# A change to a kernel

A Trainium2 kernel in raw Bass. Each change is traced through the code before it is run; then its result is given, and at the end why.

## The inputs

From the reference program:

~~~python
kernel_name = 'mk_seq_preln_d1_jaxref_r8_5d24b1'
~~~

The reference program's inputs, by name, type and shape:

~~~text
L0_attn_hidden_states: float32 [2, 1024, 128]
L0_attn_queries: float32 [128, 128]
L0_ffn_ln1_w: float32 [128]
L0_ffn_ln2_w: float32 [128]
L0_ffn_wqkv: float32 [192, 128]
L0_ffn_wo: float32 [128, 128]
L0_ffn_gate_w: float32 [8, 128]
L0_ffn_w13: float32 [8, 512, 128]
L0_ffn_w2: float32 [8, 128, 256]
~~~

## The kernel

This version passes the check below. Parts that the changes do not touch are left out, as marked.

~~~python
import concourse.bass as bass
from concourse import mybir
from contextlib import ExitStack
P = 128
B, S, HID = 2, 1024, 128
NH, NKV, HD = 16, 4, 8
REP = NH // NKV
E, FFN = 8, 256
EPS = 1e-5
T = S // P
C2 = 512
NC_ = S // C2
TC = C2 // P
NG = B * NKV
QK0, RQ0, K0, RK0, V0 = 0, 128, 256, 288, 320
WQK = 352
# ... lines 17 to 19 left out
PERIOD = """
    p0.0 s7.0.0 v10- v11- t1 p0.1 s4.0.1 s5.0.1 p1.0 s3.0.0 s6.1.1 p1.1 v0 s1.0.0 p2 s1.1.0 p3 s2.1.0
    s5.1.0 p4.0 v1 p4.1 s4.0.0 s7.0.1 p5.0 v2 v3 s6.0.1 p5.1 o1 p6.0 s3.1.0 s7.1.1 p6.1 v4 s6.0.0 p7.0
    v5 s4.1.1 p7.1 s0.1.0 s2.0.0 s6.1.0 p8.0 v6 s0.0.0 p8.1 o0 t0 p9.0 s5.1.1 p9.1 s7.1.0 s4.1.0 p10 v7
    s5.0.0 p11 v8 v9
""".split()
FIRST = """
    s0.0.0 s0.1.0 s1.0.0 s1.1.0 s2.0.0 s2.1.0 s3.0.0 s3.1.0 t0 s4.0.0 s4.0.1 s4.1.0 s4.1.1 s5.0.0 s5.0.1
# ... lines 28 to 33 stand in the diff
        return kind, nos[0], nos[1] if len(nos) > 1 else 0, 1 if word[-1] == "-" else 0
    return ("e", (kind,) + nos)
def issued(n, e):
    if e[0] == "s" or e == ("t", 0):
        return n < NG
    first, end = {("t", 1): (1, NG + 1), ("o", 0): (1, NG + 1), ("o", 1): (2, NG + 2)}[e]
# ... lines 40 to 46 stand in the diff
        words = [t for t in words if t not in early or t[0] == "e"]
    words = [t for t in words if t[0] == "e" or 0 <= n - t[3] < NG]
    if n == NG:
# ... lines 50 to 56 stand in the diff
TAIL = min(k for k, x in enumerate(_ORDER) if x[0] == NG)
def idx(n, e):
    return _INDEX[n, e]
def slot_of(n, e):
    return 1 if n >= NG else idx(n, e) % 2
def scores(n, high):
    return [e for e in stream(n) if e[0] == "s" and (e[1] >= TC) == high]
NPB = 4 * REP
NTB = 3
# ... lines 66 to 71 stand in the diff
    return min(C2, P * (i + 1) - C2 * c)
def slot_cols(c, j):
    q0 = max(0, (j - TC * c) * P)
    return q0, C2 - q0
# ... lines 76 to 83 left out
def build_program(nc, x_in, queries, ln1, ln2, wqk, wo_t, gate_t, w13_t, w2_t,
                  cos_q, sin_q, cos_k, sin_k, out):
    F, FR, BF = mybir.dt.float32, mybir.dt.float32r, mybir.dt.bfloat16
    ALU, ACT, AX = mybir.AluOpType, mybir.ActivationFunctionType, mybir.AxisListType
    ctx = ExitStack()
    with ctx:
        def sb(name, shape, dt=F, scope=ctx):
            return scope.enter_context(nc.sbuf_tensor(name, shape, dt))
        def sem(name):
            return ctx.enter_context(nc.semaphore(name))
        q_scr = nc.dram_tensor("q_scr", [NG * REP, 3, HD, S], F, kind="Internal").ap()
# ... lines 95 to 99 left out
        w13h, w13l = sb("w13h", [P, E, 2 * FFN], FR), sb("w13l", [P, E, 2 * FFN], FR)
        w2h, w2l = sb("w2h", [P, E, 2, HID], FR), sb("w2l", [P, E, 2, HID], FR)
        qmat = sb("qmat", [P, HID])
        ln1c, ln2c = sb("ln1c", [P, 1]), sb("ln2c", [P, 1])
        wqk_sb = sb("wqk_sb", [P, WQK])
        wo_sb = sb("wo_sb", [P, HID])
        gate_sb = sb("gate_sb", [P, E])
        ident = sb("ident", [P, P])
# ... lines 108 to 110 left out
        tick = sb("tick", [P, 2])
        tri = sb("tri", [P, E, E])
        v_all = sb("v_all", [P, NG, T, 32])
        warm = sb("warm", [P, 1])
        m_half = sb("m_half", [P, T])
        stats = sb("stats", [P, B * T, 6])
        mv = sb("mv", [P, B * T, 2])
# ... lines 118 to 123 stand in the diff
        neg = sb("neg", [P, NC_, 2, 2, 2, TC])
        m_rows = [sb(f"m_rows{c}", [32, P]) for c in range(NC_)]
        o_sb = [sb(f"o_sb{c}", [P, C2]) for c in range(NC_)]
        o_rec = [sb(f"o_rec{c}", [P, TC, REP]) for c in range(NC_)]
# ... lines 128 to 135 left out
        w13r, w2r = sb("w13r", [P, E, 2 * FFN], F, s_ab), sb("w2r", [P, E, 2, HID], F, s_ab)
# ... lines 137 to 139 left out
        q_stk, k_stk = [stk[i][0] for i in range(NQ)], [stk[i][1] for i in range(NQ)]
        s_a = ExitStack()
        h_a, ht_a, g_sb, m_sb, q_hi, q_lo, k_hi, k_lo = [], [], [], [], [], [], [], []
        for b in range(B):
# ... lines 144 to 151 left out
            if b == 0:
                cq, sq = sb("cq", [P, S], F, s_a), sb("sq", [P, S], F, s_a)
                ck, sk = sb("ck", [64, C2], F, s_a), sb("sk", [64, C2], F, s_a)
                t_cos = [sb(f"t_cos{i}", [P, C2], F, s_a) for i in range(2)]
# ... lines 156 to 174 left out
        sp_ = [ctx.enter_context(nc.psum_tensor(f"sp{i}", [P, 2, C2], F)) for i in range(2)]
        tb = [ctx.enter_context(nc.psum_tensor(f"tb{i}", [P, C2], F)) for i in range(NTB)]
# ... lines 177 to 179 left out
        ld_x = [sem(f"ld_x{b}") for b in range(B)]
        ld_w = sem("ld_w")
        ld_rope = sem("ld_rope")
        ld_moe = sem("ld_moe")
        cst = sem("cst")
        pad = sem("pad")
        vq = sem("vq")
# ... lines 187 to 194 stand in the diff
        a_qk = [sem(f"a_qk{b}") for b in range(B)]
        a_v, a_vs = sem("a_v"), sem("a_vs")
        a_mul = sem("a_mul")
        a_sum = sem("a_sum")
        a_hi = sem("a_hi")
        a_lo = sem("a_lo")
# ... lines 201 to 207 stand in the diff
        n_hi = sem("n_hi")
        n_rc = sem("n_rc")
        ld_m = [[sem(f"ld_m{c}{i}") for i in range(2)] for c in range(NC_)]
        t_done = sem("t_done")
# ... lines 212 to 231 left out
        d_acc = sem("d_acc")
        st = sem("st")
        block = ctx.enter_context(nc.Block())
        out_v = out.rearrange("b (t p) d -> (b t) p d", p=P)
        x_v = x_in.rearrange("b (t p) d -> b p t d", p=P)
        K_DONE, Q_DONE, QK_DONE = 16 * 3 * NC_, 16 * 3 * NC_, 16 * (REP + 2)
        o_acc = o_bank
        XA = [(BK[0], BK[1], BK[2], BK[3]), (BK[4], BK[5], BK[6], BK[7])]
        BANKS_C = [(BK[0], BK[1]), (BK[3], BK[6])]
        A_BANKS, U_BANKS = (BK[0], BK[1]), (BK[4], BK[5])
        D_ACC, D_TR = BK[7], BK[2]
        C_AT = {"act": ((2, 13, 17), (4, 15, 19)),
                "dve": ((2, 2, 3, 3, 3, 4, 4, 6, 6, 7, 8, 8, 8, 8, 8, 8, 10, 10),
                        (6, 7, 8, 9, 10, 12, 13, 16, 17, 18, 20, 21, 22, 23, 24, 25, 28, 29)),
                "root": (3, 10), "pe": ((0, 2, 6, 7, 10), (3, 5, 14, 17, 27))}
        def stage_c(engine, steps, b, at):
            for i, f in enumerate(steps):
                if C_AT[engine][b][i] == at:
# ... lines 250 to 279 stand in the diff
                                 k_scr[:, HD * n:HD * (n + 1), :]).then_inc(ld_qk[n % NQ], 16)
            def load_q(n):
                for h in range(REP):
                    r0 = RW * (h % 2)
                    sp.dma_start(q_stk[n % NQ][r0:r0 + NROW, :, h // 2, :].bitcast(F),
                                 q_scr[REP * n + h].rearrange("t d (c n) -> (t d) c n", c=NC_)
                                 ).then_inc(ld_qk[n % NQ], 16)
            def load_m(n, c):
                sp.wait_ge(s_free, idx(n, ("t", 0)) + 1 if c == 0 else idx(n + 1, ("t", 1)) + 1)
                for half in range(2):
                    r0 = RW * half + M_ROW
                    sp.dma_start(
                        q_stk[n % NQ][r0:r0 + 2, c, :, :].bitcast(F).rearrange("p t (i n) -> p (t i) n", i=TC),
                        m_rows[c][16 * half:16 * (half + 1), :]).then_inc(ld_m[c][n % 2], 16)
            def period(n):
                load_m(n, 1)
                if 3 <= n + 2 < NG:
                    if n + 2 == NKV:
                        sp.wait_ge(scr_k[1], K_DONE)
                        sp.wait_ge(scr_q[1], Q_DONE)
                    sp.wait_ge(t_done, NU * n)
                    load_k(n + 2)
                    load_q(n + 2)
                if n + 1 < NG:
# ... lines 304 to 323 stand in the diff
                sp.wait_ge(c_gc, 2 * (b + 1))
                sp.dma_start(g_scr[:, S * b:S * (b + 1)], gate_wt[b][:, :]).then_inc(gw_st, 16)
                sp.wait_ge(gw_st, 16 * (b + 1))
            def chunk(ch, first=False):
                for e in range(E):
                    if not (first and e < 4):
                        sp.wait_ge(d_sw, 2 * E * ch + 2 * (e - 4) + 2)
                    sp.dma_start(wbc[e % 4][:, :], g_scr[e:e + 1, bass.ds(C2 * ch, C2)]
                                 .broadcast_to([P, C2])).then_inc(ld_b[e % 4], 16)
                    if e == 5 and not first:
                        result(ch - 1)
            def result(ch):
                sp.wait_ge(d_acc, ch + 1)
# ... lines 337 to 348 left out
        def _(pool):
# ... lines 350 to 358 left out
            pool.affine_select(out=ident[:, :], in_=ident[:, :], compare_op=ALU.not_equal, fill=1.0,
                               base=0, pattern=[[-1, P]], channel_multiplier=1).then_inc(cst, 1)
            for k in range(2):
                for half in range(2):
                    blk = pick_bf[k][:, RW * k:RW * (k + 1)]
                    pool.wait_ge(cst, 9 + 2 * k + half)
                    pool.affine_select(out=blk, in_=blk, compare_op=ALU.not_equal, fill=1.0, base=-RW * half,
                                       pattern=[[-1, RW]], channel_multiplier=1).then_inc(cst, 1)
            for half in range(2):
                blk = mask_bf[RW * half:RW * (half + 1), :]
                pool.wait_ge(cst, 13 + half)
                pool.affine_select(out=blk, in_=blk, compare_op=ALU.is_ge, fill=MASKED, base=0,
                                   pattern=[[-1, P]], channel_multiplier=1).then_inc(cst, 1)
            pool.wait_ge(cst, 15)
            pool.affine_select(out=tri[:, :, :], in_=tri[:, :, :], compare_op=ALU.is_gt, fill=0.0,
# ... lines 374 to 407 stand in the diff
                    for t in range(REP // some):
                        if n + MASK0[s] + t:
                            pool.wait_ge(k_done, NMASK * n + MASK0[s] + t)
                        pool.wait_ge(e_done, NU * n + UNIT0[s] + 2 * t + 2)
                        p0 = (REP * s + some * t) % NPB
                        blk = pt[:, p0:p0 + some, 0:P]
                        pool.tensor_tensor(tick[:, 1:2], tick[:, 0:1], tick[:, 0:1], ALU.mult)
                        pool.affine_select(out=blk, in_=blk, compare_op=ALU.is_ge, fill=0.0, base=0,
                                           pattern=[[0, some], [1, P]], channel_multiplier=-1).then_inc(k_done, 1)
                    if last and s == C_AT["root"][0]:
                        c_root(0)
            def c_root(b):
                pool.wait_ge(c_var, b + 1)
                r = rms[:, T * b:T * (b + 1)]
                pool.tensor_tensor(r, r, m_half[:, :], ALU.pow).then_inc(c_rms, 1)
            for n in range(NG):
                period(n, last=n == NG - 1)
            def chunk(ch, first=False):
                for m in range(2 * E):
# ... lines 427 to 429 left out
                    pool.tensor_tensor(gl[m % 4][:, :], gg[m % 2][:, :], gh[m % 4][:, :].bitcast(F),
                                       ALU.subtract).then_inc(d_lo, 1)
                    if first and m == C_AT["root"][1]:
                        c_root(1)
            chunk(0, first=True)
            with pool.Fori(1, B * NC_) as ch:
# ... lines 436 to 481 stand in the diff
                e0, e1 = i * E // 2, (i + 1) * E // 2
                act.copy(w13h[:, e0:e1, :], w13r[:, e0:e1, :]).then_inc(w_hi, 1)
            for sem_, count in ((scr_k[1], K_DONE), (scr_q[1], Q_DONE)):
                act.wait_ge(sem_, count)
            def o_copy(n, c):
# ... lines 487 to 489 left out
                act.copy(o_sb[c][:, :], o_acc[:, :]).then_inc(o_cp, 1)
            def c_ot(b, X):
                for c in range(NC_):
                    act.wait_ge(c_tr, 4 * b + c + 1)
                    act.copy(ot[b][:, C2 * c:C2 * (c + 1)], X[c]).then_inc(c_cp, 1)
            def c_h2t(b, X):
                for c in range(NC_):
                    cs = slice(S * b + C2 * c, S * b + C2 * (c + 1))
# ... lines 498 to 504 left out
            def unit(n, s, k):
# ... lines 506 to 512 left out
                src = tb[v % NTB][:, 0:w * len(heads)].rearrange("p (k n) -> p k n", k=len(heads))
                act.activation(pt[:, p0:p0 + 2 * len(heads) - 1:2, 0:w], src, ACT.Exp).then_inc(e_done, 1)
            def period(n, last=False):
                for item in work(n):
                    if item[0] == "p":
                        kind, s, part, back = item
                        unit(n, s, 2 * part)
                        unit(n, s, 2 * part + 1)
                        if last:
                            for k in (2 * s, 2 * s + 1) if NARROW[s] else (2 * s + part,):
                                stage_c("act", C_STEPS, 0, k)
                    elif item[0] == "v" and item[1] in (TC - 1, NS - 1):
                        o_copy(n - item[3], 0 if item[1] == TC - 1 else 1)
# ... lines 526 to 561 left out
            act.wait_ge(d_dn, 2 * E * B * NC_)
            finish()
        @block.vector
        def _(dve):
            steps = [0]
            def link(ins):
# ... lines 568 to 611 stand in the diff
                    rows_, direct, turned, cos, sin = 64, X[2][0:64, :], X[3][0:64, :], ck[:, :], sk[:, :]
                else:
                    cs = slice(C2 * (i - 1), C2 * i)
                    rows_, direct, turned, cos, sin = P, X[2 * i - 2], X[2 * i - 1], cq[:, cs], sq[:, cs]
                tc_, ts_ = t_cos[n % 2][0:rows_, :], t_sin[0:rows_, :]
                if n >= 2:
                    dve.wait_ge(a_lo, n - 1)
                dve.wait_ge(a_qk[b], i + 1)
                dve.tensor_tensor(tc_, direct, cos, ALU.mult)
# ... lines 621 to 630 stand in the diff
                dve.wait_ge(n_hi, 2 * n + c + 1)
                dve.scalar_tensor_tensor(neg[:, c, :, 1, :, :].bitcast(FR), src, -1.0, neg[:, c, :, 0, :, :],
                                         ALU.mult, ALU.subtract).then_inc(m_neg, 1)
            def element(n, e):
                what, no = e, idx(n, e)
                src = sp_[slot_of(n, e)]
                dve.wait_ge(s_ready, no + 1)
                if what[0] == "s":
                    i, t, c = what[1:]
                    dst = mx[:, i // TC, :, t, i % TC] if c == i // TC else mx2[:, :, t, i % TC]
                    dve.reduce_max(dst, src[:, :, 0:keys_of(i, c)], AX.X).then_inc(s_free, 1)
                    if e in (scores(n, False)[-1], scores(n, True)[-1]):
                        dve.wait_ge(s_free, no + 1)
                        if i >= TC:
                            dve.tensor_tensor(mx[:, 1, :, :, :], mx[:, 1, :, :, :], mx2[:, :, :, :],
                                              ALU.max).then_inc(mx_in, 1)
                            dve.wait_ge(mx_in, n + 1)
                        negate(n, i // TC)
                elif e == ("t", 0):
                    rows(n, 0, src)
                elif e == ("t", 1):
                    rows(n - 1, 1, src)
                elif e == ("o", 0):
                    o_norm(n - 1, 0, src[:, 0, :])
                else:
                    o_norm(n - 2, 1, src[:, 0, :])
            def rows(n, c, src):
                if n:
                    dve.wait_ge(ld_m[c][(n - 1) % 2], 32 * ((n - 1) // 2 + 1))
                dve.tensor_copy(m_rows[c][:, :], src[0:32, 0, 0:P]).then_inc(s_free, 1)
            def o_norm(n, c, bk):
                src = bk.rearrange("p (i h d) -> p i h d", i=TC, h=REP)
                dve.reciprocal(o_rec[c][:, :, :], src[:, :, :, HD]).then_inc(n_rc, 1)
                dve.wait_ge(n_rc, 2 * n + c + 1)
                dst = otok[:, TC * c:TC * (c + 1), n, :].rearrange("p i (h d) -> p i h d", h=REP)
                dve.tensor_tensor(dst, src[:, :, :, 0:HD],
                                  o_rec[c][:, :, :].unsqueeze(3).broadcast_to([P, TC, REP, HD]),
                                  ALU.mult).then_inc(s_free, 1)
            c_steps = [0]
            def c_link(ins):
                c_steps[0] += 1
                ins.then_inc(cv, 1)
                dve.wait_ge(cv, c_steps[0])
# ... lines 674 to 679 stand in the diff
            def c_stats(c):
                def step(b, X):
                    for i in range(TC * c, TC * (c + 1)):
# ... lines 683 to 685 left out
            def c_ms(b, X):
# ... lines 687 to 691 left out
                dve.scalar_tensor_tensor(r, mv2[:, :, 1], EPS, r, ALU.add, ALU.add).then_inc(c_var, 1)
# ... lines 693 to 707 left out
            def c_shift(b, X):
                dve.wait_ge(c_lg, b + 1)
                src = X[0][:, 0:T * E].rearrange("p (t e) -> p t e", t=T)
# ... lines 711 to 727 left out
            def c_top2(b, X):
# ... lines 729 to 731 left out
                dve.tensor_tensor(gate_w[:, bt[b], :], ex[:, :, :],
                                  r8[:, 1, :].unsqueeze(2).broadcast_to([P, T, E]), ALU.mult).then_inc(c_w, 1)
# ... lines 734 to 741 left out
            def period(n, last=False):
                for item in work(n):
                    if item[0] == "e":
                        element(n + 1, item[1])
# ... lines 746 to 753 stand in the diff
                xs = x[:, bass.ds(TC * ch, TC), :].rearrange("p t d -> p (t d)")
                ys = y[:, bass.ds(TC * ch, TC), :].rearrange("p t d -> p (t d)")
                dve.tensor_tensor(xs, xs, ys, ALU.add).then_inc(d_x, 1)
                dve.wait_ge(d_x, ch + 1)
                dve.wait_ge(d_tr, ch + 1)
                dve.tensor_tensor(xs, xs, D_TR, ALU.add).then_inc(d_acc, 1)
            def chunk(ch, first=False):
                for m in range(2 * E):
# ... lines 762 to 765 left out
                    dve.tensor_tensor(sw[m % 2][:, :], silu[m % 2][:, :], wbc[e % 4][:, :],
                                      ALU.mult).then_inc(d_sw, 1)
# ... lines 768 to 771 left out
                    dve.tensor_tensor(gg[m % 2][:, :], sw[m % 2][:, :], U_BANKS[m % 2],
                                      ALU.mult).then_inc(d_g, 1)
# ... lines 774 to 781 left out
            with dve.Fori(2, B * NC_) as ch:
                chunk(ch)
            sum_up(B * NC_ - 1)
# ... lines 785 to 822 stand in the diff
                                         ht_a[b][:, C2 * c:C2 * (c + 1)], start=True, stop=True)
                last.then_inc(a_qk[b], 1)
            def project_q(b, c):
                if c:
                    pe.wait_ge(a_mul, 3 * b + 1)
                for bk, w0 in ((XA[b][2 * c], QK0), (XA[b][2 * c + 1], RQ0)):
                    last = pe.matmul(bk, wqk_sb[:, w0:w0 + P], ht_a[b][:, C2 * c:C2 * (c + 1)],
                                     start=True, stop=True)
                last.then_inc(a_qk[b], 1)
            def project_v(b):
                pe.wait_ge(a_mul, 3 * b + 2)
                for i in range(T):
# ... lines 835 to 850 stand in the diff
                what, no = e, idx(n, e)
                dst = sp_[slot_of(n, e)]
                if n >= NG:
                    pe.wait_ge(s_free, no)
                elif no >= 2:
# ... lines 856 to 863 stand in the diff
                        last = pe.matmul(dst[:, k, 0:w], q_stk[n % NQ][rows_[k], i // TC, t, P * (i % TC):P * (i % TC + 1)],
                                         k_stk[n % NQ][rows_[k], C2 * c:C2 * c + w], start=True, stop=not diag)
                    if diag:
                        for part in range(2):
                            for k in range(2):
                                last = pe.matmul(dst[:, k, w - P + RW * part:w],
                                                 pick_bf[part][RW * k:RW * (k + 1), :],
                                                 mask_bf[RW * k:RW * (k + 1), 0:P - RW * part],
                                                 start=False, stop=part == 1)
                    last.then_inc(s_ready, 1)
                elif what[0] == "t":
                    g, c = (n, 0) if what[1] == 0 else (n - 1, 1)
                    pe.wait_ge(m_neg, 2 * g + c + 1)
                    pe.transpose(dst[0:32, 0, 0:P], neg[:, c, :, :, :, :].rearrange("p k s t i -> p (k s t i)"),
                                 ident[:, :]).then_inc(s_ready, 1)
                else:
                    g, c = (n - 1, 0) if what[1] == 0 else (n - 2, 1)
                    pe.wait_ge(o_cp, 2 * g + c + 1)
                    for i in range(TC):
                        last = pe.transpose(dst[:, 0, P * i:P * (i + 1)], o_sb[c][:, P * i:P * (i + 1)],
                                            ident[:, :])
                    last.then_inc(s_ready, 1)
            def units(n, s, part):
# ... lines 887 to 894 left out
                for x in range(len(HEADS[s][0])):
                    for k in range(2):
# ... lines 897 to 899 left out
                        rows_ = slice(RW * (h % 2), RW * (h % 2 + 1))
# ... lines 901 to 919 left out
            def c_attn(b, X):
# ... lines 921 to 923 left out
                for c in range(NC_):
                    for i in range(TC):
                        src = otok[:, TC * c + i, NKV * b:NKV * (b + 1), :].rearrange("p g d -> p (g d)")
# ... lines 927 to 958 left out
            def period(n, last=False):
                for item in work(n):
                    if item[0] == "e":
                        element(n + 1, item[1])
                    elif item[0] == "p":
                        units(max(n, 0), item[1], item[2])
                        if last and (NARROW[item[1]] or item[2] == 1):
# ... lines 966 to 976 stand in the diff
                e, f = m // 2, m % 2
                pe.wait_ge(d_hi, 2 * E * ch + m + 1)
                for w in (w2h, w2l):
                    pe.matmul(D_ACC, w[:, e, f, :], gh[m % 4][:, :], start=m == 0 and w is w2h,
# ... lines 981 to 1026 left out
def _rope_tables():
# ... lines 1028 to 1033 left out
    scale = np.float32(HD ** -0.5)
    cq, sq = np.tile(cos * scale, (NH, 1)), np.tile(sin * scale, (NH, 1))
# ... lines 1036 to 1071 left out
~~~

## The check

Each version is built for the chip and then run in the instruction-level simulator with its race detector on. The run must end, and the outputs must be finite and agree with the reference within bounds. A version can fail by a data race, a semaphore race, a deadlock, NaN or inf, wrong values, a read of memory that it has not written, or a refusal by the build. The simulator fills memory that was never written with NaN and refuses most reads of bytes that still belong to an earlier tile.

## Change 1, to the kernel above

~~~diff
--- before.py
+++ after.py
@@ -28,6 +28,7 @@
     p0.0 s5.1.0 p0.1 s5.1.1 p1.0 s6.0.0 p1.1 s6.0.1 p2 s6.1.0 v0 p3 s6.1.1 v1 s7.0.0 v2 s7.0.1 v3
     s7.1.0 s7.1.1
 """.split()
+HEAD = FIRST.index("t0") + 1
 def token(word):
     kind, nos = word[0], tuple(int(x) for x in word[1:].rstrip("-").split("."))
     if kind in "pv":
@@ -40,7 +41,7 @@
     return first <= n < end
 def work(n):
     if n < 0:
-        return [token(w) for w in FIRST]
+        return [token(w) for w in FIRST[HEAD:]]
     words = [token(w) for w in PERIOD]
     if n == 0:
         early = [token(w) for w in FIRST]
@@ -50,7 +51,7 @@
         return [t for t in words if t[0] == "v"]
     return [t for t in words if t[0] != "e" or issued(n + 1, t[1])]
 def stream(n):
-    words = work(n - 1) if n <= NG else [("e", ("o", 1))]
+    words = [token(w) for w in FIRST] if n == 0 else work(n - 1) if n <= NG else [("e", ("o", 1))]
     return [t[1] for t in words if t[0] == "e" and issued(n, t[1])]
 _ORDER = [(n, e) for n in range(NG + 2) for e in stream(n)]
 _INDEX = {x: k for k, x in enumerate(_ORDER)}
@@ -66,6 +67,7 @@
 NQ = 3
 N_CST = 18
 N_PAD = 2 * NQ
+N_LO = 12
 RW, NROW = 64, 3 * HD
 M_ROW = RW - 2
 def keys_of(i, c):
@@ -118,6 +120,7 @@
         var_t = sb("var_t", [P, B, 2, T])
         rstd = sb("rstd", [P, B, 2, T])
         rms = sb("rms", [P, B * T])
+        nb = sb("nb", [P, B, T])
         gate_w = sb("gate_w", [P, B * T, E])
         mx = sb("mx", [P, NC_, 2, 2, TC])
         mx2 = sb("mx2", [P, 2, 2, TC])
@@ -187,8 +190,9 @@
         a_var = sem("a_var")
         a_std = sem("a_std")
         a_h = sem("a_h")
-        a_tr = sem("a_tr")
-        a_ht = sem("a_ht")
+        a_nb = sem("a_nb")
+        a_tr, a_tr2 = sem("a_tr"), sem("a_tr2")
+        a_ht, a_ht2 = sem("a_ht"), sem("a_ht2")
         a_g, a_gs = sem("a_g"), sem("a_gs")
         a_m, a_ms = sem("a_m"), sem("a_ms")
         a_att, a_x1 = sem("a_att"), sem("a_x1")
@@ -201,7 +205,9 @@
         scr_q = [sem(f"scr_q{b}") for b in range(B)]
         scr_k = [sem(f"scr_k{b}") for b in range(B)]
         w_hi, w_lo = sem("w_hi"), sem("w_lo")
+        y_n = sem("y_n")
         ld_qk = [sem(f"ld_qk{i}") for i in range(NQ)]
+        ld_qh = sem("ld_qh")
         s_ready, s_free = sem("s_ready"), sem("s_free")
         mx_in = sem("mx_in")
         m_neg = sem("m_neg")
@@ -250,30 +256,39 @@
                     f(b, BANKS_C[b])
         @block.sync
         def _(sp):
-            sp.dma_start(x[:, 0:T, :], x_v[0]).then_inc(ld_x[0], 16)
-            for dst, src in ((qmat[:, :], queries), (ln1c[:, :], ln1), (ln2c[:, :], ln2),
-                             (wqk_sb[:, :], wqk), (wo_sb[:, :], wo_t), (gate_sb[:, :], gate_t)):
+            for b in range(B):
+                sp.dma_start(x[:, T * b:T * (b + 1), :], x_v[b]).then_inc(ld_x[b], 16)
+            for dst, src in ((qmat[:, :], queries), (ln1c[:, :], ln1), (wqk_sb[:, :], wqk),
+                             (ln2c[:, :], ln2), (wo_sb[:, :], wo_t), (gate_sb[:, :], gate_t)):
                 sp.dma_start(dst, src).then_inc(ld_w, 16)
-            sp.dma_start(x[:, T:2 * T, :], x_v[1]).then_inc(ld_x[1], 16)
-            for dst, src in ((cq, cos_q), (sq, sin_q), (ck, cos_k), (sk, sin_k)):
+            for dst, src in ((ck, cos_k), (sk, sin_k), (cq, cos_q), (sq, sin_q)):
                 sp.dma_start(dst[:, :], src).then_inc(ld_rope, 16)
             sp.dma_start(w13r[:, :, :], w13_t.rearrange("e h f -> h e f")).then_inc(ld_moe, 16)
             sp.dma_start(w2r[:, :, :, :],
                          w2_t.rearrange("e (t p) h -> p e t h", p=P)).then_inc(ld_moe, 16)
             def write_k(b):
+                rows_ = slice(NKV * HD * b, NKV * HD * (b + 1))
                 sp.wait_ge(a_hi, 3 * b + 1)
-                sp.wait_ge(a_lo, 3 * b + 1)
-                rows_ = slice(NKV * HD * b, NKV * HD * (b + 1))
-                for t, part in enumerate((k_hi[b], k_lo[b], k_hi[b])):
+                for t, part in ((0, k_hi[b]), (2, k_hi[b]), (1, k_lo[b])):
+                    if t == 1:
+                        sp.wait_ge(a_lo, 3 * b + 1)
                     for c in range(NC_):
                         sp.dma_start(k_scr[t, rows_, C2 * c:C2 * (c + 1)],
                                      part[32 * c:32 * (c + 1), :].bitcast(F)).then_inc(scr_k[b], 16)
             def write_q(b, c):
                 sp.wait_ge(a_hi, 3 * b + 2 + c)
-                sp.wait_ge(a_lo, 3 * b + 2 + c)
                 for t, part in enumerate((q_hi[b], q_hi[b], q_lo[b])):
+                    if t == 2:
+                        sp.wait_ge(a_lo, 3 * b + 2 + c)
                     sp.dma_start(q_scr[NKV * REP * b:NKV * REP * (b + 1), t, :, C2 * c:C2 * (c + 1)],
                                  part[:, C2 * c:C2 * (c + 1)].bitcast(F)).then_inc(scr_q[b], 16)
+            def load_half_q(c):
+                sp.wait_ge(scr_q[0], 16 * 3 * (c + 1))
+                for h in range(REP):
+                    r0 = RW * (h % 2)
+                    sp.dma_start(q_stk[0][r0:r0 + NROW, c, h // 2, :].bitcast(F),
+                                 q_scr[h, :, :, C2 * c:C2 * (c + 1)].rearrange("t d n -> (t d) n")
+                                 ).then_inc(ld_qh if c else ld_qk[0], 16)
             def load_k(n):
                 for half in range(2):
                     sp.dma_start(k_stk[n % NQ][RW * half:RW * half + NROW, :].bitcast(F),
@@ -304,20 +319,20 @@
                     load_m(n + 1, 0)
             write_k(0)
             write_q(0, 0)
-            write_q(0, 1)
-            sp.wait_ge(pad, N_PAD)
+            sp.wait_ge(pad, 2)
             sp.wait_ge(scr_k[0], K_DONE)
             load_k(0)
-            sp.wait_ge(scr_q[0], Q_DONE)
-            load_q(0)
+            load_half_q(0)
+            write_q(0, 1)
+            load_half_q(1)
+            for n in (1, 2):
+                sp.wait_ge(pad, 2 * (n + 1))
+                load_k(n)
+                load_q(n)
+            load_m(0, 0)
             write_k(1)
-            load_k(1)
-            load_q(1)
             write_q(1, 0)
-            load_k(2)
-            load_q(2)
             write_q(1, 1)
-            load_m(0, 0)
             for n in range(NG):
                 period(n)
             def gate_store(b):
@@ -374,34 +389,23 @@
                                base=0, pattern=[[1, E], [-1, E]], channel_multiplier=0).then_inc(cst, 1)
             pool.memset(v_all[:, :, :, HD:HD + 1], 1.0).then_inc(cst, 1)
             pool.memset(v_all[:, :, :, HD + 1:32], 0.0).then_inc(cst, 1)
-            for i in range(NQ):
-                pool.memset(q_stk[i][:, :, :, :].bitcast(F), 0.0).then_inc(pad, 1)
-                pool.memset(k_stk[i][:, :].bitcast(F), 1.0).then_inc(pad, 1)
-            pool.wait_ge(pad, N_PAD)
-            for n in range(3 * B):
-                b, i = n // 3, n % 3
-                t = t_cos[n % 2]
-                cs = slice(C2 * (i - 1), C2 * i)
-                if n:
-                    pool.wait_ge(a_lo, n)
-                pool.wait_ge(a_hi, n + 1)
-                if i == 0:
-                    pool.tensor_tensor(k_lo[b][:, :], t[0:64, :], k_hi[b][:, :].bitcast(F),
-                                       ALU.subtract).then_inc(a_lo, 1)
-                else:
-                    pool.tensor_tensor(q_lo[b][:, cs], t[:, :], q_hi[b][:, cs].bitcast(F),
-                                       ALU.subtract).then_inc(a_lo, 1)
-            pool.wait_ge(a_lo, 3 * B)
-            pool.wait_ge(w_hi, 1)
-            pool.tensor_tensor(w2l[:, :, :, :], w2r[:, :, :, :], w2h[:, :, :, :].bitcast(F),
-                               ALU.subtract).then_inc(w_lo, 1)
-            for i in range(2):
-                pool.wait_ge(w_hi, 2 + i)
-                e0, e1 = i * E // 2, (i + 1) * E // 2
-                pool.tensor_tensor(w13l[:, e0:e1, :], w13r[:, e0:e1, :],
-                                   w13h[:, e0:e1, :].bitcast(F), ALU.subtract).then_inc(w_lo, 1)
+            def aside(n):
+                e0, e1 = 2 * n, 2 * n + 2
+                pool.wait_ge(w_hi, 1)
+                pool.tensor_tensor(w2l[:, e0:e1, :, :], w2r[:, e0:e1, :, :], w2h[:, e0:e1, :, :].bitcast(F),
+                                   ALU.subtract).then_inc(w_lo, 1)
+                pool.wait_ge(w_hi, 2 + n // 2)
+                for e in (e0, e0 + 1):
+                    pool.tensor_tensor(w13l[:, e, :], w13r[:, e, :], w13h[:, e, :].bitcast(F),
+                                       ALU.subtract).then_inc(w_lo, 1)
+                pool.wait_ge(a_tr2, 2 * B)
+                for k in range(B * T * n // 4, B * T * (n + 1) // 4):
+                    pool.tensor_scalar(y[:, k, :], x[:, k, :], mv[:, k, 0:1],
+                                       rstd[:, k // T, 0, k % T:k % T + 1], ALU.subtract, ALU.mult).then_inc(y_n, 1)
             def period(n, last=False):
                 for s, (c, j) in enumerate(SLOTS):
+                    if s == TC and n < 4:
+                        aside(n)
                     if not DIAG[s]:
                         continue
                     some = REP if NARROW[s] else 2
@@ -436,46 +440,76 @@
                 chunk(ch)
         @block.scalar
         def _(act):
-            def copy_t(b, n, banks, scale=None):
+            def copy_t(b, c):
+                act.wait_ge(a_tr, 2 * b + c + 1)
+                act.copy(ht_a[b][:, C2 * c:C2 * (c + 1)], XA[b][1 + c]).then_inc(a_ht, 1)
+            def copy_t2(b):
                 for c in range(NC_):
-                    act.wait_ge(a_tr, 2 * n + c + 1)
-                    dst = ht_a[b][:, C2 * c:C2 * (c + 1)]
-                    if scale is None:
-                        act.copy(dst, banks[c]).then_inc(a_ht, 1)
-                    else:
-                        act.activation(dst, banks[c], ACT.Copy, scale=scale).then_inc(a_ht, 1)
+                    act.wait_ge(a_tr2, 2 * b + c + 1)
+                    act.activation(ht_a[b][:, C2 * c:C2 * (c + 1)], XA[b][2 + c], ACT.Copy,
+                                   scale=ln1c[:, 0:1]).then_inc(a_ht2, 1)
+            def normalise(b, which):
+                act.wait_ge(a_nb, B * which + b + 1)
+                for i in range(T):
+                    last = act.activation(h_a[b][:, i, :], x[:, T * b + i, :], ACT.Identity,
+                                          bias=nb[:, b, i:i + 1], scale=rstd[:, b, which, i:i + 1])
+                    if i % TC == TC - 1:
+                        last.then_inc(a_h, 1)
+            def copy_g(b):
+                act.wait_ge(a_g, b + 1)
+                act.copy(g_sb[b][:, :], XA[b][0][:, 0:HID]).then_inc(a_gs, 1)
+            def copy_m(b):
+                act.wait_ge(a_m, b + 1)
+                act.copy(m_sb[b][:, :], XA[b][3][:, 0:HID]).then_inc(a_ms, 1)
+            def high_parts(b):
+                act.wait_ge(a_sum, 3 * b + 1)
+                act.copy(k_hi[b][:, :], t_cos[(3 * b) % 2][0:64, :]).then_inc(a_hi, 1)
+                for c in range(NC_):
+                    act.wait_ge(a_sum, 3 * b + 2 + c)
+                    act.copy(q_hi[b][:, C2 * c:C2 * (c + 1)], t_cos[(3 * b + 1 + c) % 2][:, :]).then_inc(a_hi, 1)
+            def copy_v(b):
+                act.wait_ge(a_v, b + 1)
+                act.copy(v_all[:, NKV * b:NKV * (b + 1), :, 0:HD].rearrange("p g t d -> p t g d"),
+                         XA[b][0][:, 0:T * NKV * HD].rearrange("p (t g d) -> p t g d", t=T, g=NKV)
+                         ).then_inc(a_vs, 1)
             act.wait_ge(cst, 2)
             act.activation(warm[:, :], warm[:, :], ACT.Sqrt)
+            def pads(i):
+                act.activation(q_stk[i].rearrange("p c t n -> p (c t n)"), tick[:, 0:1].broadcast_to([P, 2 * S]),
+                               ACT.Copy).then_inc(pad, 1)
+                act.activation(k_stk[i][:, :], m_half[:, 0:1].broadcast_to([P, S]),
+                               ACT.Copy, scale=-2.0).then_inc(pad, 1)
+            act.wait_ge(cst, 8)
+            pads(0)
             def root(b, n):
                 act.wait_ge(a_var, n)
                 act.activation(var_t[:, b, :, :], var_t[:, b, :, :], ACT.Sqrt).then_inc(a_std, 1)
             root(0, 1)
-            for b in range(B):
-                X = XA[b]
-                if b == 1:
-                    root(0, 3)
-                act.wait_ge(a_g, b + 1)
-                act.copy(g_sb[b][:, :], X[0][:, 0:HID]).then_inc(a_gs, 1)
-                if b == 0:
-                    root(1, 2)
-                copy_t(b, b, X[1:3])
-                act.wait_ge(a_m, b + 1)
-                act.copy(m_sb[b][:, :], X[3][:, 0:HID]).then_inc(a_ms, 1)
-            copy_t(0, B, XA[0][2:4], ln1c[:, 0:1])
+            normalise(0, 0)
+            root(1, 2)
+            normalise(1, 0)
+            copy_g(0)
+            copy_t(0, 0)
+            copy_m(0)
+            copy_t(0, 1)
+            pads(1)
+            root(0, 3)
+            normalise(0, 1)
+            copy_g(1)
+            act.wait_ge(ld_w, 16 * 6)
+            copy_t2(0)
+            act.wait_ge(cst, N_CST)
+            high_parts(0)
+            copy_v(0)
+            copy_t(1, 0)
+            copy_m(1)
+            copy_t(1, 1)
+            pads(2)
             root(1, 4)
-            copy_t(1, B + 1, XA[1][2:4], ln1c[:, 0:1])
-            for b in range(B):
-                act.wait_ge(a_sum, 3 * b + 1)
-                act.copy(k_hi[b][:, :], t_cos[(3 * b) % 2][0:64, :]).then_inc(a_hi, 1)
-                act.wait_ge(a_sum, 3 * b + 2)
-                act.copy(q_hi[b][:, 0:C2], t_cos[(3 * b + 1) % 2][:, :]).then_inc(a_hi, 1)
-                act.wait_ge(a_sum, 3 * b + 3)
-                act.copy(q_hi[b][:, C2:S], t_cos[(3 * b + 2) % 2][:, :]).then_inc(a_hi, 1)
-                act.wait_ge(a_v, b + 1)
-                act.wait_ge(cst, N_CST)
-                act.copy(v_all[:, NKV * b:NKV * (b + 1), :, 0:HD].rearrange("p g t d -> p t g d"),
-                         XA[b][0][:, 0:T * NKV * HD].rearrange("p (t g d) -> p t g d", t=T, g=NKV)
-                         ).then_inc(a_vs, 1)
+            normalise(1, 1)
+            copy_t2(1)
+            high_parts(1)
+            copy_v(1)
             act.wait_ge(ld_moe, 32)
             act.copy(w2h[:, :, :, :], w2r[:, :, :, :]).then_inc(w_hi, 1)
             for i in range(2):
@@ -568,44 +602,43 @@
                 steps[0] += 1
                 ins.then_inc(vq, 1)
                 dve.wait_ge(vq, steps[0])
-            def variance(b):
-                for i in range(T * b, T * (b + 1)):
+            bt = [slice(T * b, T * (b + 1)) for b in range(B)]
+            def tile_stats(b, c):
+                for i in range(T * b + TC * c, T * b + TC * (c + 1)):
                     last = dve.bn_stats(stats[:, i, :], x[:, i, :])
                 link(last)
+            def variance(b):
                 for i in range(T * b, T * (b + 1)):
                     last = dve.bn_aggr(mv[:, i, :], stats[:, i, :])
                 link(last)
                 dve.tensor_scalar(var_t[:, b, 0, :], mv[:, bt[b], 1], EPS, None, ALU.add)
                 dve.tensor_scalar(var_t[:, b, 1, :], mv[:, bt[b], 1], 1.0 + EPS, EPS * EPS,
                                   ALU.mult, ALU.add).then_inc(a_var, 1)
-            def inverse(b, n):
-                dve.wait_ge(a_std, n)
+            def inverse(b, which):
+                dve.wait_ge(a_std, B * which + b + 1)
                 link(dve.reciprocal(rstd[:, b, :, :], var_t[:, b, :, :]))
-            def normalise(b, dst, which, ready=None):
-                for i in range(T):
-                    k = T * b + i
-                    last = dve.tensor_scalar(dst(i), x[:, k, :], mv[:, k, 0:1],
-                                             rstd[:, b, which, i:i + 1], ALU.subtract, ALU.mult)
-                    if ready is not None and i % TC == TC - 1:
-                        last.then_inc(ready, 1)
-            bt = [slice(T * b, T * (b + 1)) for b in range(B)]
-            for b in range(B):
-                dve.wait_ge(ld_x[b], 16)
-                variance(b)
-                inverse(b, b + 1)
-                normalise(b, lambda i: h_a[b][:, i, :], 0, a_h)
-            for b in range(B):
+                dve.scalar_tensor_tensor(nb[:, b, :], mv[:, bt[b], 0], -1.0, rstd[:, b, which, :],
+                                         ALU.mult, ALU.mult).then_inc(a_nb, 1)
+            def add_attention(b):
                 for c in range(NC_):
                     dve.wait_ge(a_att, 2 * b + c + 1)
                     xs = x[:, T * b + TC * c:T * b + TC * (c + 1), :].rearrange("p t d -> p (t d)")
-                    last = dve.tensor_tensor(xs, xs, XA[b][c], ALU.add)
-                    last.then_inc(a_x1, 1)
-                dve.wait_ge(a_x1, 2 * (b + 1))
+                    dve.tensor_tensor(xs, xs, XA[b][c], ALU.add).then_inc(a_x1, 1)
+                    dve.wait_ge(a_x1, 2 * b + c + 1)
+                    tile_stats(b, c)
                 variance(b)
-                inverse(b, B + b + 1)
-                normalise(b, lambda i: h_a[b][:, i, :], 1, a_h)
-            dve.wait_ge(ld_rope, 64)
-            for n in range(3 * B):
+                inverse(b, 1)
+            def low_part(n):
+                b, i = n // 3, n % 3
+                t, cs = t_cos[n % 2], slice(C2 * (i - 1), C2 * i)
+                dve.wait_ge(a_hi, n + 1)
+                if i == 0:
+                    dve.tensor_tensor(k_lo[b][:, :], t[0:64, :], k_hi[b][:, :].bitcast(F),
+                                      ALU.subtract).then_inc(a_lo, 1)
+                else:
+                    dve.tensor_tensor(q_lo[b][:, cs], t[:, :], q_hi[b][:, cs].bitcast(F),
+                                      ALU.subtract).then_inc(a_lo, 1)
+            def rotate(n, behind=None):
                 b, i = n // 3, n % 3
                 X = XA[b]
                 if i == 0:
@@ -621,10 +654,22 @@
                 if n:
                     dve.wait_ge(a_sum, n)
                 dve.tensor_tensor(ts_, turned, sin, ALU.mult).then_inc(a_mul, 1)
+                if behind is not None:
+                    low_part(behind)
                 dve.wait_ge(a_mul, n + 1)
                 dve.tensor_tensor(tc_, tc_, ts_, ALU.add).then_inc(a_sum, 1)
             for b in range(B):
-                normalise(b, lambda i: y[:, T * b + i, :], 0)
+                dve.wait_ge(ld_x[b], 16)
+                for c in range(NC_):
+                    tile_stats(b, c)
+                variance(b)
+                inverse(b, 0)
+            add_attention(0)
+            dve.wait_ge(ld_rope, 64)
+            for n in range(3):
+                rotate(n)
+                low_part(n)
+            add_attention(1)
             def negate(n, c):
                 src = mx[:, c, :, :, :]
                 dve.tensor_scalar(neg[:, c, :, 0, :, :].bitcast(FR), src, -1.0, None, ALU.mult).then_inc(n_hi, 1)
@@ -674,6 +719,7 @@
             def c_x2(c):
                 def step(b, X):
                     dve.wait_ge(c_wo, 2 * b + c + 1)
+                    dve.wait_ge(y_n, T * b + TC * (c + 1))
                     ys = y[:, T * b + TC * c:T * b + TC * (c + 1), :].rearrange("p t d -> p (t d)")
                     c_link(dve.tensor_tensor(ys, ys, X[c], ALU.add))
                 return step
@@ -746,8 +792,12 @@
                     elif last and item[0] == "p" and (NARROW[item[1]] or item[2] == 1):
                         stage_c("dve", C_STEPS, 0, item[1])
             dve.wait_ge(cst, N_CST)
-            for e in stream(0):
-                element(0, e)
+            for word in FIRST[:HEAD]:
+                element(0, token(word)[1])
+            for n in range(3, 6):
+                rotate(n, n - 1 if n > 3 else None)
+            low_part(5)
+            period(-1)
             for n in range(NG):
                 period(n, last=n == NG - 1)
             def sum_up(ch):
@@ -785,38 +835,41 @@
         @block.tensor
         def _(pe):
             pe.wait_ge(cst, N_CST)
-            def transposes(b, n, banks):
-                for c in range(NC_):
-                    pe.wait_ge(a_h, 2 * n + c + 1)
-                    for i in range(TC):
-                        last = pe.transpose(banks[c][:, P * i:P * (i + 1)], h_a[b][:, TC * c + i, :],
-                                            ident[:, :])
-                    last.then_inc(a_tr, 1)
-            for b in range(B):
-                X = XA[b]
+            def gram(b):
                 for i in range(T):
                     if i % TC == 0:
                         pe.wait_ge(a_h, 2 * b + i // TC + 1)
-                    last = pe.matmul(X[0][:, 0:HID], h_a[b][:, i, :], h_a[b][:, i, :],
+                    last = pe.matmul(XA[b][0][:, 0:HID], h_a[b][:, i, :], h_a[b][:, i, :],
                                      start=i == 0, stop=i == T - 1)
                 last.then_inc(a_g, 1)
-                transposes(b, b, X[1:3])
-                if b == 0:
-                    pe.wait_ge(ld_w, 16 * 6)
+            def turn(b, c, bank):
+                for i in range(TC):
+                    last = pe.transpose(bank[:, P * i:P * (i + 1)], h_a[b][:, TC * c + i, :], ident[:, :])
+                return last
+            def times_gram(b):
+                pe.wait_ge(ld_w, 16 * 6)
                 pe.wait_ge(a_gs, b + 1)
-                pe.matmul(X[3][:, 0:HID], qmat[:, :], g_sb[b][:, :], start=True,
+                pe.matmul(XA[b][3][:, 0:HID], qmat[:, :], g_sb[b][:, :], start=True,
                           stop=True).then_inc(a_m, 1)
+            def attend(b):
+                turn(b, 0, XA[b][1]).then_inc(a_tr, 1)
+                times_gram(b)
+                turn(b, 1, XA[b][2]).then_inc(a_tr, 1)
                 pe.wait_ge(a_ms, b + 1)
                 for c in range(NC_):
                     pe.wait_ge(a_ht, 2 * b + c + 1)
                     for i in range(TC):
                         t = TC * c + i
-                        last = pe.matmul(X[c][:, P * i:P * (i + 1)], ht_a[b][:, P * t:P * (t + 1)],
+                        last = pe.matmul(XA[b][c][:, P * i:P * (i + 1)], ht_a[b][:, P * t:P * (t + 1)],
                                          m_sb[b][:, :], start=True, stop=True)
                     last.then_inc(a_att, 1)
+            def turn_again(b):
+                for c in range(NC_):
+                    pe.wait_ge(a_h, 2 * (B + b) + c + 1)
+                    turn(b, c, XA[b][2 + c]).then_inc(a_tr2, 1)
             def project_k(b):
                 X = XA[b]
-                pe.wait_ge(a_ht, 2 * B + 2 * (b + 1))
+                pe.wait_ge(a_ht2, 2 * (b + 1))
                 for bk, w0 in ((X[2], K0), (X[3], RK0)):
                     for c in range(NC_):
                         last = pe.matmul(bk[32 * c:32 * (c + 1), :], wqk_sb[:, w0:w0 + 32],
@@ -835,16 +888,15 @@
                     last = pe.matmul(XA[b][0][:, 32 * i:32 * (i + 1)], ht_a[b][:, P * i:P * (i + 1)],
                                      wqk_sb[:, V0:V0 + 32], start=True, stop=True)
                 last.then_inc(a_v, 1)
-            transposes(0, B, XA[0][2:4])
+            gram(0)
+            attend(0)
+            gram(1)
+            turn_again(0)
             project_k(0)
             project_q(0, 0)
-            transposes(1, B + 1, XA[1][2:4])
             project_q(0, 1)
             project_v(0)
-            project_k(1)
-            project_q(1, 0)
-            project_q(1, 1)
-            project_v(1)
+            attend(1)
             pe.wait_ge(a_mul, 3)
             pe.wait_ge(a_vs, 1)
             def element(n, e):
@@ -856,8 +908,10 @@
                     pe.wait_ge(s_free, no - 1)
                 if what[0] == "s":
                     i, t, c = what[1:]
-                    if e == stream(n)[0] or e == [x for x in stream(n) if x[0] == "s"][0]:
+                    if e == [x for x in stream(n) if x[0] == "s"][0]:
                         pe.wait_ge(ld_qk[n % NQ], QK_DONE * (n // NQ + 1))
+                    if n == 0 and e == scores(0, True)[0]:
+                        pe.wait_ge(ld_qh, 16 * REP)
                     w, diag = keys_of(i, c), c == i // TC
                     rows_ = [slice(RW * k, RW * k + M_ROW) for k in range(2)]
                     for k in range(2):
@@ -966,11 +1020,19 @@
                             stage_c("pe", C_STEPS, 0, item[1])
                     else:
                         times_v(max(n, 0) - item[3], item[1])
+            for word in FIRST[:HEAD - 1]:
+                element(0, token(word)[1])
+            turn_again(1)
+            project_k(1)
+            element(0, token(FIRST[HEAD - 1])[1])
+            project_q(1, 0)
+            project_q(1, 1)
+            project_v(1)
             period(-1)
             for n in range(NG):
                 period(n, last=n == NG - 1)
             period(NG)
-            pe.wait_ge(w_lo, 3)
+            pe.wait_ge(w_lo, N_LO)
             pe.wait_ge(c_lo, 2)
             pe.wait_ge(c_gc, 2)
             def down(ch, m):
~~~

### Trace

1. Hunks in order.
 - HEAD=9 is added; `work(-1)` starts after t0; `stream(0)` still lists all of FIRST.
 - N_LO=12; SBUF `nb` (64 bytes per partition); semaphores a_nb, a_tr2, a_ht2, y_n, ld_qh.
 - SP: load order, split waits in write_k/write_q, `load_half_q`, pads awaited per slot, load_m(0,0) earlier.
 - Pool: loses the pad memsets and low parts; gains `aside` (w2l, w13l, y).
 - ACT: normalises h_a, writes the pads, and is reordered.
 - DVE: statistics, low_part, rotate; b=1 rotation moves after t0; c_x2 waits y_n.
 - PE: regrouped; b=1 projections fall after the first eight scores; w_lo waits 12.

2. Do the index tables change? `FIRST.index("t0")` is 8, after s0.0.0 to s3.1.0, so HEAD is 9. PE runs FIRST[:8], FIRST[8], then period(-1) with FIRST[9:]. DVE runs FIRST[:9], then period(-1), where `element(n + 1, item[1])` gives element(0). Every element runs once, in stream order, on both. The dropped `e == stream(n)[0]` was redundant, since a score that heads the stream is also its first score.

3. Start of ACT and DVE. DVE variance(0) makes a_var 1; ACT root(0,1) makes a_std 1; inverse(0,0) waits 1, writes rstd with `link`, then nb, giving a_nb 1. normalise(0,0) waits a_nb 1 and gives a_h 1 and 2. For b=1 the counts are a_var 2, a_std 2, a_nb 2, a_h 3 and 4. The second round is B+b+1 = 3 and 4 for a_nb and a_std, with roots 3 and 4. x·rstd + (−mean·rstd) is the old formula. All operands are SBUF fp32, and ScalarE takes [128,1] bias and scale.

4. PE batch 0. gram(0) waits a_h 1, 2. turn c0 goes to X[1] (a_tr 1); times_gram waits a_gs 1 and writes X[3]; turn c1 goes to X[2] (a_tr 2). ACT runs copy_g, copy_t(0,0), copy_m, copy_t(0,1), matching that order. The attend matmuls write X[0] after a_gs, and X[1] after a_ht 2, which includes the read of X[1]. DVE adds X[c] after a_att. No cycle, and each bank's reader has finished before its rewrite.

5. Are x, h_a, nb or rstd rewritten under a reader? DVE rewrites x after a_att, which follows PE's a_h waits, so ACT's reads are complete. normalise(0,1) rewrites h_a[0] after a_nb 3, which is behind a_att 2, after both turns; MATMULs complete in program order by the Trainium skill's TensorE page. copy_t2 rewrites ht_a after a_tr2, later on PE than the attend matmuls.

6. Projection of batch 0. turn_again(0) waits a_h 5, 6 and writes X[2], X[3], whose readers ended in a_ht 2 and a_ms 1. project_k waits a_ht2 2. rotate(0) to rotate(2), each followed by low_part, need a_hi 1 to 3. ACT reaches high_parts(0) after copy_t2(0), with no dependence on add_attention(1). rotate(2) rewrites t_cos[0] with a_lo ≥ 1 and a_hi 1 already met. Then copy_v(0) waits a_v 1, which waits a_mul 2. Fine.

7. Batch 1, tested for a cycle. attend(1) follows project_v(0); ACT has copy_g(1) done, then copy_t(1,0), copy_m(1), copy_t(1,1). DVE add_attention(1) needs a_att 3, 4 and a_std 4; ACT root(1,4) waits a_var 4. DVE then serves eight scores and waits for t0. PE, after eight scores, waits a_h 7, 8 and a_ht2 4; ACT normalise(1,1) needs only a_nb 4, which DVE posted before its scores. t0 is issued before project_q(1,0), and project_q(1,1) waits a_mul 4 from rotate(3), which DVE reaches after t0. No cycle.

8. rotate(3) to rotate(5) with a delayed low part. rotate(4) waits a_lo 3 (from low_part(2)) and runs low_part(3) after a_hi 4; rotate(5) waits a_lo 4, writes t_cos[1] and runs low_part(4) after a_hi 5; low_part(5) waits a_hi 6. ACT's (3b)%2 = 1, then 0, 1 agree. ts_ waits a_sum n. Each buffer's last reader precedes its rewrite.

9. Can early scores collide in PSUM with batch 1? The BK list is left out; sp_ was already used after only `a_mul, 3` and `a_vs, 1`, which fits XA[0] as the sp banks and XA[1] as tb and o_bank. Those two waits still precede element. Units in period(-1) use tb after project_v(1); their opening lines are left out, but that adjacency to batch 1's last readers existed before and the guards there are untouched.

10. SP loads. load_k gives 32 and load_half_q(0) gives 64 on ld_qk[0]: 96 = QK_DONE. Its scr_q wait of 48 precedes the issue of write_q(0,1), so only the first three DMAs can meet it. The c=1 half counts 64 on ld_qh; PE waits 16·REP = 64 at the first high score. Tiles i<4 read only q_stk index 0. Loads 1 and 2 come after scr_q 96 and pad 4, 6. write_k's order (0,2,1) keeps t matched with hi, hi, lo. load_m(0,0) waits s_free 9, reachable without write_k(1).

11. Pads. ACT writes k_stk as m_half·(−2) and q_stk as tick, after cst 8. The ident select is followed by a wait on 9, so it is the ninth increment and eight memsets precede it. Needing one are warm, ident, tick, m_half, two picks, mask and tri: eight. Their lines are left out; m_half serves as a pow exponent for rms, so −0.5 fits and gives 1.0. The value of tick is not printed; zero is required. Whether q_stk items accept `.rearrange` directly is also unprinted. Both remain residual risks, not findings. 2·S = 2048 equals the q_stk free size, and SP waits pad before any load.

12. aside. w_lo gains 3 for each of four trips: 12 = N_LO. Trips 0, 1 wait w_hi 2 (experts 0–3), and 2, 3 wait w_hi 3. SLOTS has a visit at s=4 in each period, and NG=8 covers n<4. y tiles 4n to 4n+3 give y_n 16; c_x2 waits 4, 8, 12, 16. `a_tr2, 2 * B` carries, through a_h 8 and a_nb 4, the final x, mv and rstd of both batches, the same inputs as the old y. Pool touches no PSUM.

13. Do late raw weights or phase-A buffers meet reuse? w13r lives in s_ab, named apart from s_a. mx, neg, m_rows, q_stk and v_all are allocated before s_a opens, so the early scores touch none of its space. ACT's pt writes still wait scr_k[1] and scr_q[1]. The allocations after s_a are left out.

14. Weighing: no fault was met. The riskiest new access is Pool's late y read of x, mv and rstd, closed by `pool.wait_ge(a_tr2, 2 * B)`; next is the early score overlap, closed by `pe.wait_ge(a_mul, 3)` and `pe.wait_ge(a_vs, 1)`. What remains is the unprinted tick value, the handle's rearrange and the unit guards. The forecast is a pass.

Verdict before the run: it passes the check (chance of passing: 83 in 100).

### Result

The version passed the check. It also gave the right result on a Trainium2 chip.

## Why change 1 passed

A near version failed with a semaphore race:

~~~text
SemaphoreRace: SP (I-94) increments semaphore 137:ld_qk0 from 96 to 112 and is not ordered after PE (I-3771)'s wait for it >= 96, which can be met by SP (I-81) (incremented it to 16), SP (I-82) (incremented it to 32), SP (I-84) (incremented it to 48), SP (I-85) (incremented it to 64), SP (I-86) (incremented it to 80), SP (I-87) (incremented it to 96) and also by SP (I-82) (incremented it to 32), SP (I-84) (incremented it to 48), SP (I-85) (incremented it to 64), SP (I-86) (incremented it to 80), SP (I-87) (incremented it to 96) and this update: on hardware the wait may pass after either.
~~~

From that version to this one (the hunks that bear on the fault; 2 others are left out):

~~~diff
--- before.py
+++ after.py
@@ -208,4 +208,5 @@
         y_n = sem("y_n")
         ld_qk = [sem(f"ld_qk{i}") for i in range(NQ)]
+        ld_qh = sem("ld_qh")
         s_ready, s_free = sem("s_ready"), sem("s_free")
         mx_in = sem("mx_in")
@@ -241,6 +242,4 @@
         x_v = x_in.rearrange("b (t p) d -> b p t d", p=P)
         K_DONE, Q_DONE, QK_DONE = 16 * 3 * NC_, 16 * 3 * NC_, 16 * (REP + 2)
-        def qk_done(n, high=True):
-            return QK_DONE * (n // NQ + 1) + (16 * REP if n % NQ == 0 and (n or high) else 0)
         o_acc = o_bank
         XA = [(BK[0], BK[1], BK[2], BK[3]), (BK[4], BK[5], BK[6], BK[7])]
@@ -291,5 +289,5 @@
                     sp.dma_start(q_stk[0][r0:r0 + NROW, c, h // 2, :].bitcast(F),
                                  q_scr[h, :, :, C2 * c:C2 * (c + 1)].rearrange("t d n -> (t d) n")
-                                 ).then_inc(ld_qk[0], 16)
+                                 ).then_inc(ld_qh if c else ld_qk[0], 16)
             def load_k(n):
                 for half in range(2):
@@ -912,7 +910,7 @@
                     i, t, c = what[1:]
                     if e == [x for x in stream(n) if x[0] == "s"][0]:
-                        pe.wait_ge(ld_qk[n % NQ], qk_done(n, False))
+                        pe.wait_ge(ld_qk[n % NQ], QK_DONE * (n // NQ + 1))
                     if n == 0 and e == scores(0, True)[0]:
-                        pe.wait_ge(ld_qk[0], qk_done(0))
+                        pe.wait_ge(ld_qh, 16 * REP)
                     w, diag = keys_of(i, c), c == i // TC
                     rows_ = [slice(RW * k, RW * k + M_ROW) for k in range(2)]
~~~

The near version broke at the split load of group 0's q. `load_half_q(0)` and `load_half_q(1)` come from the same function, and PE must start low scores after the first half only.

In the passing version `ld_qk[0]` receives `load_k(0)`, 2 × 16 = 32, and `load_half_q(0)`, 4 × 16 = 64. The sum is 96 = `QK_DONE`, PE's first wait. `.then_inc(ld_qh if c else ld_qk[0], 16)` sends the second half elsewhere, and PE meets it with `pe.wait_ge(ld_qh, 16 * REP)`, 64.

The near version put both halves on `ld_qk[0]`. Its message lists six SP increments reaching 96 (I-81, 82, 84 to 87) and then I-94 from 96 to 112. By SP's printed order I-88 to I-92 are `write_q(0, 1)` and I-93 is the wait on `scr_q[0]`, so I-94 is the first DMA of `load_half_q(1)`. SP waits there for nothing that follows PE's wait, and by the message I-94 is ordered neither after PE's wait for 96 nor after all the increments that it counted.

The message reports that race. The Trainium skill's DMA page warns of two DMAs in flight on one semaphore, where the later one's early engine completions can fill the count while the earlier data is missing; here SP waits on `scr_q[0]` for `write_q(0, 1)`, issued after those six loads, before it issues I-94, so that this happens in the near version is not shown. What the near version does on a chip is not run.

The next increment of `ld_qk[0]` is `load_k(3)`, behind `sp.wait_ge(t_done, NU * n)` with n = 1; the lines that raise `t_done` are left out.

The trace in hindsight. The forecast was right. Step 10 decided it: it counted 32 + 64 = 96 on `ld_qk[0]` and 64 on `ld_qh`. It did not ask what one semaphore for both halves would do, nor follow the next increment, `load_k(3)`; step 14 ranked Pool's y read as the riskiest access instead.



Step 9 guessed the bank list, step 11 the memsets before cst 8, and step 12 the length of `SLOTS`; step 11 left the value of `tick` open and step 13 the later allocations. The pass and the chip run settle that `tick` and the direct `q_stk[i].rearrange` serve, and that the build accepts them. They show no fault from the unprinted banks or allocations, without printing them.

To carry over. When one group of DMA loads is split so that a consumer starts after the first part, check that the second part increments a different semaphore, or is issued only after the consumer's wait for the first has passed or after the first part's increments have all arrived.
